# A change to a kernel

A Trainium2 kernel in raw Bass. Each change is traced through the code before it is run; then its result is given, and at the end why.

## The inputs

From the reference program:

~~~python
kernel_name = 'mk_seq_postln_d1_jaxref_r2_e5f0d8'
~~~

The reference program's inputs, by name, type and shape:

~~~text
L0_attn_x: float32 [2, 4096, 512]
L0_attn_h_filter: float32 [4, 512]
L0_attn_g_filter: float32 [4, 512]
L0_attn_h_synth: float32 [4, 512]
L0_attn_g_synth: float32 [4, 512]
L0_attn_norm_gamma: float32 [512]
L0_attn_norm_beta: float32 [512]
L0_ffn_w_gate: int32 [1536, 512]
L0_ffn_w_up: int32 [1536, 512]
L0_ffn_w_down: int32 [512, 1536]
~~~

## The kernel

This version passes the check below. Parts that the changes do not touch are left out, as marked.

~~~python
from contextlib import ExitStack
import concourse.bass as bass
from concourse import mybir
P = 128
BATCHES, SEQ, C = 2, 4096, 512
HID = 1536
NC = C // P
NH = HID // P
TOK = 1024
PER_BATCH = SEQ // TOK
ITERS = BATCHES * PER_BATCH
BLK = 512
SUBS = TOK // P
DSUB = BLK // P
M1 = TOK // 2
M2 = TOK // 4
XW = TOK + 6
LW = M1 + 2
QW = M2 + 3
HEAD = 32
LN_EPS = 1e-5
ATTN_EPS = 1e-6
X1_SCALE = 2048.0
H_SCALE = 0.125
WSCALE = 1.0 / 127.0
PIECES = 12
PW = HID
F32 = mybir.dt.float32
F16 = mybir.dt.float16
I32 = mybir.dt.int32
ALU = mybir.AluOpType
ACT = mybir.ActivationFunctionType
H0, G0, S0, T0 = 0, 4, 8, 12
S12, S01, S23, T12, T01, T23 = 16, 17, 18, 19, 20, 21
# ... lines 35 to 81 stand in the diff
        (THIS, "exp", 0)]
# ... lines 83 to 89 stand in the diff
                   if 0 <= _s - lag < DSUB]
N_HIGH1, N_LOW1, N_BAND2, N_SYN2, N_SYN1A, N_SYN1B, N_KEYS, N_BLOCKS = 8, 8, 7, 9, 5, 5, 5, 5
AHEAD = PER_BATCH + 1
RING = 4
CHUNK_HEADS = P // HEAD
def mixer_ffn(nc, x_tok, x_chan, taps, gamma, beta, edge, weights, identity, block_mask, head_mask, out):
    q_dram = nc.dram_tensor("q_scratch", [P, BATCHES, NC, SEQ // 4 + 3], F32, kind="Internal").ap()
    den_dram = nc.dram_tensor("den_scratch", [P, QW], F32, kind="Internal").ap()
    h2_dram = nc.dram_tensor("h2_scratch", [P, BATCHES, NC, SEQ // 4 + 3], F32, kind="Internal").ap()
    with ExitStack() as ctx:
        def sb(name, shape, dt=F32):
            return ctx.enter_context(nc.sbuf_tensor(name, shape, dt))
        def sem(name):
            return ctx.enter_context(nc.semaphore(name))
        w16 = sb("w16", [P, PIECES * PW], F16)
# ... lines 105 to 107 left out
        edge_sb = sb("edge_sb", [P, 2 * ITERS])
# ... lines 109 to 112 left out
        xa = sb("xa", [P, NC, XW])
        l1 = sb("l1", [P, NC, LW])
        l2 = sb("l2", [P, NC, M2])
        h2 = sb("h2", [P, NC, M2])
        keys = sb("keys", [P, NC, M2])
# ... lines 118 to 124 left out
        xb = sb("xb", [P, NC, XW])
        q_in = sb("q_in", [P, NC, QW])
        h2_in = sb("h2_in", [P, NC, QW])
        h1_mem = sb("h1_mem", [P, NC * LW])
        h1 = h1_mem[:, :].rearrange("p (c n) -> p c n", c=NC)
        kvt = h1_mem[:, 0:NC * 4 * P].rearrange("p (c n) -> p c n", c=NC)
        low = sb("low", [P, 2, LW])
# ... lines 132 to 135 left out
        x1 = sb("x1", [P, SUBS, C])
        junk = sb("junk", [P, C], F16)
        rs1 = sb("rs1", [P, SUBS, 5])
        rs2 = sb("rs2", [P, SUBS, 6])
# ... lines 140 to 163 left out
        l1_first, band2_first, low1_step, band2_step = (sem("l1_first"), sem("band2_first"), sem("low1_step"),
# ... lines 165 to 169 left out
        h1_first, low_first, high1_step = sem("h1_first"), sem("low_first"), sem("high1_step")
        den_ready, den_step, qk_ready, att_done = sem("den_ready"), sem("den_step"), sem("qk_ready"), sem("att_done")
        st_den, ld_att = sem("st_den"), [sem(f"ld_att{c}") for c in range(NC)]
        syn2_step, syn1a_step, syn1b_step = sem("syn2_step"), sem("syn1a_step"), sem("syn1b_step")
        s_ready, s_out, nmean1, s_squares, s_centred = (sem("s_ready"), sem("s_out"), sem("nmean1"),
# ... lines 175 to 188 left out
        def before(steps):
            def run(names, index, batch):
                for name, n in names:
                    if name in steps:
                        steps[name](index, batch, n)
# ... lines 194 to 196 left out
        def before_analyses(eng, steps):
            def analysis(a, batch=0):
                for which, name, n in OPEN:
                    if name not in steps:
                        continue
                    if which is THIS:
                        steps[name](a, batch, n)
                    elif not first(a):
                        steps[name](a - 1, 0, n)
            analysis(0)
            analysis(1)
            with eng.Fori(2, PER_BATCH) as a:
                analysis(a)
            analysis(PER_BATCH, 1)
        def first(index):
            return isinstance(index, int) and index == 0
        def closed_before(j, batch):
            return batch == 0 or (isinstance(j, int) and j == PER_BATCH)
        def iterations(eng, body):
# ... lines 216 to 219 left out
            with eng.Fori(PER_BATCH, ITERS - 1) as i:
                body(i, 1, False, False)
            body(ITERS - 1, 1, False, True)
        def beside(b, k, i, batch, analysis, last, steps):
            for which, name, n in BESIDE.get((b, k), []):
                if name not in steps:
                    continue
                if which is NOW:
                    steps[name](i, batch, n)
                elif which is NEXT and not (last and batch == 1):
                    steps[name](i + 1, batch + (1 if last and not analysis else 0), n)
                elif which is ANA and analysis:
                    steps[name](i + AHEAD, 1, n)
                elif which is LATE and batch == 0 and (name != "blocks" or not analysis):
                    steps[name](i + PER_BATCH, 1, n)
        block = ctx.enter_context(nc.Block())
        @block.sync
# ... lines 237 to 244 stand in the diff
                load_xa(a + 1, 2 * p + 1)
            def keys_store(a, batch, _):
                at = (a - PER_BATCH * batch) * M2 + 1
                hold(sp, band2_step, (a + 1) * NC * N_BAND2)
                sp.dma_start(h2_dram[:, batch, :, bass.ds(at, M2)], h2[:, :, :]).then_inc(st_h2, 16)
                hold(sp, keys_step, (a + 1) * N_KEYS)
                sp.dma_start(q_dram[:, batch, :, bass.ds(at, M2)], keys[:, :, :]).then_inc(st_q, 16)
            def load_xb(j):
                sp.dma_start(xb[:, :, :], x_chan[:, bass.ds(j, 1), :, :].rearrange("p a c n -> p (a c) n")
                             ).then_inc(ld_xb, 16)
            def load_bands(j, batch):
                at = (j - PER_BATCH * batch) * M2
                hold(sp, st_q, 16 * PER_BATCH * (batch + 1))
                hold(sp, st_h2, 16 * PER_BATCH * (batch + 1))
                sp.dma_start(q_in[:, :, :], q_dram[:, batch, :, bass.ds(at, QW)]).then_inc(ld_q, 16)
# ... lines 260 to 262 left out
            def norm3(j, batch, t):
# ... lines 264 to 266 left out
                for w, (x1_part, ready) in enumerate(((x1_hi, x1_hi_ready), (x1_lo, x1_lo_ready))):
                    hold(sp, ready, SUBS * j + t + 1)
                    sp.dma_start_transpose(x1_part[:, b, :, u * P:(u + 1) * P], x1_tok[:, u, w, :]
                                           ).then_inc(x1_turned[w][u], 16)
            def reload(j, batch, t):
                if isinstance(j, int) and j == ITERS - 1 and t >= 4:
# ... lines 273 to 275 left out
                load_xt(j + (t + 4) // SUBS, (t + 4) % SUBS)
            def dens(j, batch, _):
                hold(sp, den_step, 2 * (j + 1))
                sp.dma_start(den_dram[:, :], den[:, :]).then_inc(st_den, 16)
                hold(sp, st_den, 16 * (j + 1))
                for c in range(NC):
                    rows = den_dram[c * HEAD:c * HEAD + CHUNK_HEADS, :]
                    sp.dma_start(att[:, c, :], rows[:, None, :].to_broadcast([CHUNK_HEADS, HEAD, QW])
                                 ).then_inc(ld_att[c], 16)
            def load_weights(a, batch, _):
                if isinstance(a, int) and a == PER_BATCH:
                    return
                for n in range(3):
                    if not first(a):
                        hold(sp, w_cast, 3 * a)
                    sp.dma_start(stage[:, n * PW:(n + 1) * PW], weights[:, bass.ds((a * 3 + n) * PW, PW)]
# ... lines 292 to 298 stand in the diff
                    load_bands(0, 0)
                    for t in range(4):
                        load_xt(0, t)
# ... lines 302 to 308 stand in the diff
                load_xa(0, c)
            for dst, src in ((coef[:, :, 0:16], taps), (edge_sb[:, :], edge), (ident[:, :], identity),
                             (mask[:, :], block_mask), (head_of[:, :], head_mask), (gamma_b[:, :], gamma), (beta_b[:, :], beta)):
                sp.dma_start(dst, src).then_inc(ld_const, 16)
            hold(sp, set_dve, 1)
            for dram in (q_dram, h2_dram):
                for at, width in ((0, 1), (SEQ // 4 + 1, 2)):
                    sp.dma_start(dram[:, :, :, at:at + width], zeros[:, 0:8 * width].rearrange(
                        "p (b c w) -> p b c w", b=BATCHES, c=NC), allow_slow_non_contiguous=True
                        ).then_inc(zero_pads, 16)
            load_xb(0)
            before_analyses(sp, {**steps, "out1": out1, "weights": load_weights, "kv": first_bands})
            run(FIRST_MIX + FIRST_NORM, 0, 0)
            def store_out(B, t):
                hold(sp, out_done, DSUB * B + t + 1)
                sp.dma_start(out[bass.ds(B * BLK + t * P, P), :], z[:, t, :]).then_inc(st_out[t], 16)
            def body(i, batch, analysis, last):
                more = not (last and batch == 1)
                for b in range(2):
                    for k in range(NH + DSUB):
                        if (b, k) == (0, 0) and more:
# ... lines 330 to 335 stand in the diff
            iterations(sp, body)
            for t in range(DSUB):
                hold(sp, st_out[t], 16 * (2 * ITERS + 1))
        @block.tensor
        def _(pe):
            def turn(a, batch, c):
                bank = (ps_x, ps_y)[c % 2]
                if c == 0:
                    pe.wait_ge(keys_step, (a + 1) * N_KEYS - 1)
                    if batch == 1:
                        pe.wait_ge(s_out, SUBS * (a - PER_BATCH) + 6)
                    elif not first(a):
                        pe.wait_ge(kv_added, a)
                if c == 1 and batch == 1:
                    pe.wait_ge(den_step, 2 * (a - PER_BATCH + 1))
                if c >= 2:
                    pe.wait_ge(turn_out, NC * a + c - 1)
                for n, src in enumerate((keys[:, c, 0:P], keys[:, c, P:2 * P], l2[:, c, 0:P], l2[:, c, P:2 * P])):
                    mm = pe.transpose(bank[:, n * P:(n + 1) * P], src, ident[:, :])
                mm.then_inc(turned, 1)
            def kv(a, batch, _):
                pe.wait_ge(turn_out, NC * (a + 1))
                for c in range(NC):
                    for n in range(2):
                        mm = pe.matmul(ps_x[:, c * P:(c + 1) * P], kvt[:, c, n * P:(n + 1) * P],
                                       kvt[:, c, (2 + n) * P:(3 + n) * P], start=(n == 0), stop=(n == 1))
                mm.then_inc(kv_ready, 1)
            def dens(j, batch, _):
                pe.wait_ge(ld_q, 16 * (j + 1))
                pe.wait_ge(blocks_step, N_BLOCKS * (batch + 1))
                if closed_before(j, batch):
                    pe.wait_ge(turn_out, NC * (j + PER_BATCH))
# ... lines 368 to 370 left out
                mm.then_inc(den_ready, 1)
            def attend(j, batch, c):
                if c == 0:
                    if first(j):
                        pe.wait_ge(kv_added, PER_BATCH)
                    else:
                        pe.wait_ge(s_out, SUBS * j)
                else:
                    pe.wait_ge(att_done, NC * j + c)
                pe.matmul(ps_x[:, 0:QW], kv_blocks[:, c, :], q_in[:, c, :], start=True, stop=True
                          ).then_inc(qk_ready, 1)
            def norm1(j, batch, t):
                if t == 0:
                    pe.wait_ge(syn1b_step, N_SYN1B * NC * (j + 1))
                    pe.wait_ge(att_done, NC * (j + 1))
                else:
                    pe.wait_ge(s_out, SUBS * j + t)
                if t == 6 and batch == 0:
                    pe.wait_ge(kv_added, j + PER_BATCH + 1)
                for c in range(NC):
                    mm = pe.transpose(ps_x[:, c * P:(c + 1) * P], s_chan[:, c, t * P:(t + 1) * P], ident[:, :])
                mm.then_inc(s_ready, 1)
            steps = {"turn": turn, "kv": kv, "dens": dens, "attend": attend, "norm1": norm1}
            def gate_up(B, b, k):
                if k == 0:
                    for u in range(DSUB):
                        pe.wait_ge(x1_turned[0][u], 16 * (B + 1))
                        pe.wait_ge(x1_turned[1][u], 16 * (B + 1))
                for g in range(2):
                    pe.wait_ge((silu_done, h_mul)[g], NH * B + k + 1)
                    for c in range(NC):
                        w = w16[:, (g * NC + c) * PW + k * P:(g * NC + c) * PW + (k + 1) * P]
                        pe.matmul(ps_gu[k % 2][g][:, :], w, x1_hi[:, b, c, :], start=(c == 0), stop=False)
                        mm = pe.matmul(ps_gu[k % 2][g][:, :], w, x1_lo[:, b, c, :], start=False, stop=(c == NC - 1))
                    mm.then_inc((gate_ready, up_ready)[g], 1)
# ... lines 406 to 421 left out
            def body(i, batch, analysis, last):
                for b in range(2):
                    for k in range(NH):
                        gate_up(2 * i + b, b, k)
                        beside(b, k, i, batch, analysis, last, steps)
                    for t in range(DSUB):
                        beside(b, NH + t, i, batch, analysis, last, steps)
                        down(2 * i + b, t, range(NH // 2))
                        beside(b, NH + t + 0.5, i, batch, analysis, last, steps)
                        down(2 * i + b, t, range(NH // 2, NH))
            def conv1(a, batch, c):
                half = LW // 2
                pe.wait_ge(ld_xa[c], 16 * (a + 1))
                for n in range(2):
                    for k in range(4):
                        at = 2 * n * half + k
                        mm = pe.matmul(ps_gu[c - 2][n][:, 0:half], diag(8 * (c - 2) + k),
                                       xa[:, c, at:at + 2 * half - 1:2], start=(k == 0), stop=(k == 3))
                mm.then_inc(conv1_ready, 1)
            def conv2(a, batch, c):
                pe.wait_ge(low1_step, (2 * a + 2) * N_LOW1)
                for g in range(2):
                    for k in range(4):
                        mm = pe.matmul(ps_d[c - 2][:, g * M2:(g + 1) * M2], diag(8 * (c - 2) + 4 * g + k),
                                       l1[:, c, k:k + 2 * M2 - 1:2], start=(k == 0), stop=(k == 3))
                mm.then_inc(conv2_ready, 1)
            def h_conv(j, batch, c):
                half = LW // 2
                pe.wait_ge(ld_xb, 16)
                pe.wait_ge(l1_first, NC * PER_BATCH + c + 1)
                for n in range(2):
                    for k in range(4):
                        at = 2 * n * half + k
                        mm = pe.matmul(ps_gu[c - 2][n][:, 0:half], diag(8 * (c - 2) + 4 + k),
                                       xb[:, c, at:at + 2 * half - 1:2], start=(k == 0), stop=(k == 3))
# ... lines 457 to 459 left out
            before_analyses(pe, {**steps, "conv1": conv1, "conv2": conv2})
            run = before({**steps, "h_conv": h_conv})
# ... lines 462 to 465 left out
        def _(act):
            def first_tap(dst, src, c, tap, done):
                nc.scalar.activation(dst, src, ACT.Copy, scale=coef[:, c, tap:tap + 1]).then_inc(done, 1)
            def low1(a, batch, p):
                for c in (2 * p, 2 * p + 1):
                    act.wait_ge(ld_xa[c], 16 * (a + 1))
                    if c == 0 and not first(a):
                        act.wait_ge(band2_step, NC * N_BAND2 * a)
                    first_tap(l1[:, c, :], xa[:, c, 0:2 * LW - 1:2], c, H0, l1_first)
            def band2(a, batch, c):
                act.wait_ge(low1_step, (2 * a + c // 2 + 1) * N_LOW1)
# ... lines 477 to 480 left out
                first_tap(l2[:, c, :], l1[:, c, 0:2 * M2 - 1:2], c, H0, band2_first)
                first_tap(h2[:, c, :], l1[:, c, 0:2 * M2 - 1:2], c, G0, band2_first)
            def exp(a, batch, _):
                act.wait_ge(band2_step, NC * N_BAND2 * (a + 1))
                nc.scalar.activation(keys[:, :, :], keys[:, :, :], ACT.Exp).then_inc(exp_done, 1)
            def turn(a, batch, c):
                act.wait_ge(turned, NC * a + c + 1)
                if c == 0:
                    if batch == 1:
                        act.wait_ge(syn1a_step, N_SYN1A * NC * (a - PER_BATCH + 1))
# ... lines 491 to 493 left out
            def high1(j, batch, p):
                if p == 0:
                    act.wait_ge(ld_xb, 16 * (j + 1))
                    if not first(j):
                        act.wait_ge(syn1a_step, N_SYN1A * NC * j)
                    if closed_before(j, batch):
                        act.wait_ge(kv_ready, j + PER_BATCH)
                for c in (2 * p, 2 * p + 1):
                    first_tap(h1[:, c, :], xb[:, c, 0:2 * LW - 1:2], c, G0, h1_first)
            def synth2(j, batch, c):
                if c == 0:
                    act.wait_ge(ld_h2, 16 * (j + 1))
                if not (isinstance(j, int) and NC * j + c < 2):
                    act.wait_ge(syn1b_step, N_SYN1B * (NC * j + c - 1))
                u = M2 + 1
                first_tap(low[:, c % 2, 0:2 * u - 1:2], h2_in[:, c, 0:u], c, T01, low_first)
                first_tap(low[:, c % 2, 1:2 * u:2], h2_in[:, c, 0:u], c, T0, low_first)
            def norm1(j, batch, t):
                act.wait_ge(s_ready, SUBS * j + t + 1)
                nc.scalar.activation(x1[:, t, :], ps_x[:, :], ACT.Copy, accum_out=rs1[:, t, 0:1]).then_inc(s_out, 1)
            def norm1q(j, batch, t):
                act.wait_ge(nmean1, SUBS * j + t + 1)
                nc.scalar.activation(junk[:, :], x1[:, t, :], ACT.Square, bias=rs1[:, t, 1:2],
                                     accum_out=rs1[:, t, 2:3]).then_inc(s_squares, 1)
            def normq(j, batch, t):
                act.wait_ge(nmean2, SUBS * j + t + 1)
                nc.scalar.activation(junk[:, :], x1[:, t, :], ACT.Square, bias=rs2[:, t, 1:2],
                                     accum_out=rs2[:, t, 2:3]).then_inc(r_squares, 1)
            def normx(j, batch, t):
                act.wait_ge(shift2, SUBS * j + t + 1)
                act.wait_ge(r_squares, SUBS * j + t + 1)
# ... lines 525 to 528 left out
            early = {"low1": low1, "band2": band2, "high1": high1, "synth2": synth2, "norm1": norm1, "turn": turn}
            late = {"exp": exp, "norm1q": norm1q, "normq": normq, "normx": normx}
            def out1(a, batch, c):
                half = LW // 2
                act.wait_ge(conv1_ready, 2 * a + c - 1)
                nc.scalar.activation(l1[:, c, 0:half], ps_gu[c - 2][0][:, 0:half], ACT.Copy)
                nc.scalar.activation(l1[:, c, half:LW], ps_gu[c - 2][1][:, 0:half], ACT.Copy
                                     ).then_inc(l1_first, 1)
# ... lines 537 to 541 left out
            def cast_weights(a, batch, _):
                if isinstance(a, int) and a == PER_BATCH:
# ... lines 544 to 548 left out
            def first_high(a, batch, _):
                if isinstance(a, int) and a == PER_BATCH:
                    high1(0, 0, 0)
            def h_out(j, batch, c):
                half = LW // 2
                act.wait_ge(h_conv_ready, c - 1)
                nc.scalar.activation(h1[:, c, 0:half], ps_gu[c - 2][0][:, 0:half], ACT.Copy)
                nc.scalar.activation(h1[:, c, half:LW], ps_gu[c - 2][1][:, 0:half], ACT.Copy
                                     ).then_inc(h1_first, 1)
            act.wait_ge(coef_ready, 6)
            before_analyses(act, {**early, **late, "out1": out1, "out2": out2, "cast": cast_weights,
                                  "mix": first_high})
            run = before({**early, **late, "h_out": h_out})
# ... lines 562 to 570 left out
            def body(i, batch, analysis, last):
                for b in range(2):
                    B = 2 * i + b
                    for k in range(NH):
# ... lines 575 to 578 left out
                        beside(b, k, i, batch, analysis, last, early)
                        act.wait_ge(h_mul, NH * B + k + 3)
                        nc.scalar.activation(h_hi[:, k, :], h_f[:, k % RING, :], ACT.Copy).then_inc(hi_done, 1)
                        beside(b, k, i, batch, analysis, last, late)
                    for t in range(DSUB):
                        beside(b, NH + t, i, batch, analysis, last, early)
                        if t > 0:
                            square(B, t - 1)
                        beside(b, NH + t, i, batch, analysis, last, late)
                        if t > 0:
                            normalise(B, t - 1)
                        beside(b, NH + t + 0.5, i, batch, analysis, last, early)
                        beside(b, NH + t + 0.5, i, batch, analysis, last, late)
# ... lines 592 to 595 left out
        def _(pool):
# ... lines 597 to 604 left out
            def xbeta(j, batch, t):
# ... lines 606 to 608 left out
            def norm1(j, batch, t):
                pool.wait_ge(s_out, SUBS * j + t + 1)
                nc.gpsimd.tensor_tensor(rs1[:, t, 1:2], rs1[:, t, 0:1], minus_part[:, :], ALU.mult
                                        ).then_inc(nmean1, 1)
            def norm1q(j, batch, t):
                n = SUBS * j + t + 1
# ... lines 615 to 620 left out
            def normx(j, batch, t):
                n = SUBS * j + t + 1
# ... lines 623 to 626 left out
            def norm2(j, batch, t):
                pool.wait_ge(r_ready, SUBS * j + t + 1)
# ... lines 629 to 638 left out
            def normq(j, batch, t):
                scale_and_shift(rs2[:, t, :], SUBS * j + t + 1, r_squares, LN_EPS, X1_SCALE ** -2,
                                var2, rstd2, shift2)
            steps = {"norm1": norm1, "norm1q": norm1q, "xbeta": xbeta, "norm2": norm2, "normq": normq,
                    "normx": normx}
            before(steps)(FIRST_NORM, 0, 0)
            def body(i, batch, analysis, last):
                for b in range(2):
                    for k in range(NH + DSUB):
                        beside(b, k, i, batch, analysis, last, steps)
                        if k >= NH:
                            t = k - NH
                            n = DSUB * (2 * i + b) + t + 1
                            beside(b, k + 0.5, i, batch, analysis, last, steps)
# ... lines 653 to 659 left out
        def _(dve):
            V = nc.vector
            V.memset(zeros[:], 0.0).then_inc(set_dve, 1)
            V.memset(kv_sum[:], 0.0).then_inc(h_mul, 2)
            V.memset(z_sum[:], 0.0).then_inc(z_done, 2)
            dve.wait_ge(ld_const, 112)
            for dst, a, b in ((S12, S0 + 1, S0 + 2), (S01, S0, S0 + 1), (S23, S0 + 2, S0 + 3),
                              (T12, T0 + 1, T0 + 2), (T01, T0, T0 + 1), (T23, T0 + 2, T0 + 3)):
                V.tensor_tensor(coef[:, :, dst:dst + 1], coef[:, :, a:a + 1], coef[:, :, b:b + 1], ALU.add
                                ).then_inc(coef_ready, 1)
            dve.wait_ge(coef_ready, 6)
            for t in range(DSUB):
                V.memset(h_f[:, 0, t:t + 1], 0.0).then_inc(st_out[t], 16)
            V.memset(h_f[:, 1, 0:1], 0.0).then_inc(silu_done, 2)
            V.memset(h_f[:, 1, 1:2], 0.0).then_inc(lo_done, RING)
            def tap(acc, src, c, n, add=None):
                return V.scalar_tensor_tensor(out=acc, in0=src, scalar=coef[:, c, n:n + 1],
                                              in1=acc if add is None else add, op0=ALU.mult, op1=ALU.add)
# ... lines 678 to 697 stand in the diff
                dve.wait_ge(band2_first, 2 * (NC * a + c + 1))
                for k in range(1, 4):
                    for which, (band, g) in enumerate(((l2, H0), (h2, G0))):
                        if k > 1:
                            dve.wait_ge(band2_step, n + 2 * (k - 1) + which - 1)
                        tap(band[:, c, :], l1[:, c, k:k + 2 * M2 - 1:2], c, g + k).then_inc(band2_step, 1)
                dve.wait_ge(band2_step, n + 5)
                if c == 0 and not first(a):
                    dve.wait_ge(turned, NC * a)
                    dve.wait_ge(st_q, 16 * a)
                V.tensor_scalar(keys[:, c, :], l2[:, c, :], 0.0, None, ALU.min).then_inc(band2_step, 1)
            def keys_sum(a, batch, _):
                dve.wait_ge(exp_done, a + 1)
                for c in range(NC):
                    V.scalar_tensor_tensor(out=keys[:, c, :], in0=l2[:, c, :], scalar=0.0, in1=keys[:, c, :],
                                           op0=ALU.max, op1=ALU.add, accum_out=z_part[:, c:c + 1]
                                           ).then_inc(keys_step, 1)
                dve.wait_ge(keys_step, N_KEYS * a + NC)
                V.tensor_tensor(z_sum[:, :], z_sum[:, :], z_part[:, :], ALU.add).then_inc(keys_step, 1)
            def kv(a, batch, _):
                dve.wait_ge(kv_ready, a + 1)
                V.tensor_tensor(kv_sum[:, :], ps_x[:, :], kv_sum[:, :], ALU.add).then_inc(kv_added, 1)
            def blocks(a, batch, _):
                dve.wait_ge(kv_added, PER_BATCH * (batch + 1))
                V.tensor_tensor(kv_blocks[:, :, :], kv_sum[:, :].rearrange("p (c n) -> p c n", c=NC),
                                mask[:, None, :].to_broadcast([P, NC, P]), ALU.mult).then_inc(blocks_step, 1)
                dve.wait_ge(keys_step, N_KEYS * PER_BATCH * (batch + 1))
# ... lines 725 to 732 stand in the diff
                    dve.wait_ge(st_den, 16 * j)
                V.tensor_scalar(den[:, :], ps_y[:, 0:QW], ATTN_EPS, None, ALU.add).then_inc(den_step, 1)
                dve.wait_ge(den_step, 2 * j + 1)
                V.reciprocal(den[:, :], den[:, :]).then_inc(den_step, 1)
            def attend(j, batch, c):
                dve.wait_ge(qk_ready, NC * j + c + 1)
                dve.wait_ge(ld_att[c], 16 * (j + 1))
                V.tensor_tensor(att[:, c, :], ps_x[:, 0:QW], att[:, c, :], ALU.mult).then_inc(att_done, 1)
            def synth2(j, batch, c):
                n = (NC * j + c) * N_SYN2
                u = M2 + 1
                a_, h_ = att[:, c, :], h2_in[:, c, :]
                odd, even = low[:, c % 2, 0:2 * u - 1:2], low[:, c % 2, 1:2 * u:2]
                dve.wait_ge(low_first, 2 * (NC * j + c + 1))
                tap(even, h_[:, 1:1 + u], c, T12).then_inc(syn2_step, 1)
                tap(odd, h_[:, 1:1 + u], c, T23).then_inc(syn2_step, 1)
                dve.wait_ge(syn2_step, n + 1)
                tap(even, h_[:, 2:2 + u], c, T0 + 3).then_inc(syn2_step, 1)
                dve.wait_ge(att_done, NC * j + c + 1)
                dve.wait_ge(syn2_step, n + 2)
                tap(odd, a_[:, 0:u], c, S01).then_inc(syn2_step, 1)
                dve.wait_ge(syn2_step, n + 3)
                tap(even, a_[:, 0:u], c, S0).then_inc(syn2_step, 1)
                dve.wait_ge(syn2_step, n + 4)
                tap(odd, a_[:, 1:1 + u], c, S23).then_inc(syn2_step, 1)
                dve.wait_ge(syn2_step, n + 5)
                tap(even, a_[:, 1:1 + u], c, S12).then_inc(syn2_step, 1)
                dve.wait_ge(syn2_step, n + 7)
# ... lines 761 to 769 stand in the diff
                tap(even, h1[:, c, 0:M1], c, T0, xb[:, c, 3:3 + TOK - 1:2]).then_inc(syn1a_step, 1)
# ... lines 771 to 784 stand in the diff
                dve.wait_ge(syn1a_step, (NC * j + c + 1) * N_SYN1A)
# ... lines 786 to 795 stand in the diff
                V.scalar_tensor_tensor(out=x1[:, t, :], in0=x1[:, t, :], scalar=rs1[:, t, 1:2],
                                       in1=gamma_b[:, :], op0=ALU.add, op1=ALU.mult).then_inc(s_centred, 1)
                dve.wait_ge(s_centred, s + 1)
                dve.wait_ge(x_beta, s + 1)
                dve.wait_ge(rstd1, s + 1)
# ... lines 801 to 807 stand in the diff
                dve.wait_ge(l1_first, NC * a + c + 1)
                edges(l1[:, c, :], a).then_inc(low1_step, N_LOW1 // 2)
            def out2(a, batch, c):
                dve.wait_ge(band2_first, 2 * (NC * a + c + 1))
                V.tensor_scalar(keys[:, c, :], l2[:, c, :], 0.0, None, ALU.min).then_inc(band2_step, N_BAND2)
            def kv_add(a, batch, _):
                kv(a, batch, 0)
                if isinstance(a, int) and a == PER_BATCH - 1:
                    blocks(a, batch, 0)
                    dve.wait_ge(blocks_step, N_BLOCKS)
                    V.memset(kv_sum[:], 0.0).then_inc(sums_zero, 1)
                    V.memset(z_sum[:], 0.0).then_inc(sums_zero, 1)
# ... lines 820 to 826 stand in the diff
            before_analyses(dve, {**{name: steps[name] for name in steps if name != "kv"}, "out1": out1,
                                  "out2": out2, "kv_add": kv_add, "mix": first_high})
            run = before({**steps, "h_out": h_out})
            run(FIRST_MIX + FIRST_NORM, 0, 0)
            def body(i, batch, analysis, last):
                for b in range(2):
                    B = 2 * i + b
                    for k in range(NH):
                        n = NH * B + k
                        if k == 0:
                            beside(b, k, i, batch, analysis, last, steps)
                        dve.wait_ge(silu_done, n + 3)
                        dve.wait_ge(up_ready, n + 1)
                        V.scalar_tensor_tensor(out=h_f[:, k % RING, :], in0=ps_gu[k % 2][1][:, :],
                                               scalar=WSCALE * H_SCALE / X1_SCALE, in1=h_f[:, k % RING, :],
                                               op0=ALU.mult, op1=ALU.mult).then_inc(h_mul, 1)
                        if 0 < k < NH - 1:
                            beside(b, k, i, batch, analysis, last, steps)
# ... lines 845 to 847 left out
                        if k == NH - 1:
                            beside(b, k, i, batch, analysis, last, steps)
                    for t in range(DSUB):
                        n = DSUB * B + t
                        beside(b, NH + t, i, batch, analysis, last, steps)
                        beside(b, NH + t + 0.5, i, batch, analysis, last, steps)
# ... lines 854 to 860 left out
def kernel(L0_attn_x, L0_attn_h_filter, L0_attn_g_filter, L0_attn_h_synth, L0_attn_g_synth,
# ... lines 862 to 868 left out
    x_chan = np.stack([padded[:, j // PER_BATCH, :, j % PER_BATCH * TOK:j % PER_BATCH * TOK + XW]
                       for j in range(ITERS)], axis=1)
# ... lines 871 to 878 left out
    weights = np.ascontiguousarray(np.concatenate([wg, wu, wd], axis=1))
    edge = np.ones((P, ITERS, 2), np.float32)
    edge[:, 0::PER_BATCH, 0] = 0.0
    edge[:, PER_BATCH - 1::PER_BATCH, 1] = 0.0
    edge = edge.reshape(P, 2 * ITERS)
# ... lines 884 to 888 left out
    for name, a in (("x_tok", x.reshape(BATCHES * SEQ, C)), ("x_chan", x_chan), ("taps", taps), ("gamma", gamma), ("beta", beta),
                    ("edge", edge), ("weights", weights), ("identity", identity), ("block_mask", block_mask),
# ... lines 891 to 897 left out
~~~

## The check

Each version is built for the chip and then run in the instruction-level simulator with its race detector on. The run must end, and the outputs must be finite and agree with the reference within bounds. A version can fail by a data race, a semaphore race, a deadlock, NaN or inf, wrong values, a read of memory that it has not written, or a refusal by the build. The simulator fills memory that was never written with NaN and refuses most reads of bytes that still belong to an earlier tile. The race detector takes semaphore waits and drains, with what follows from them, as order. Queue order serves between TensorE's matmuls and transposes, except in the row-tile case below; on another engine it does not order a compute instruction's write after an earlier compute instruction's read, whatever the distance. It also counts as data races, when nothing orders them, two engines on one PSUM bank and 32-partition quadrant, reads included; two matmuls from different row tiles of one tiling mode into one bank and quadrant; and two Pool instructions in which different Q7 cores both read or both write the same 16 partitions, the cores being counted from each operand's start partition. A wait on an engine's compute instruction covers its earlier compute instructions. Most reads of SBUF or PSUM bytes last written under another tensor's name are refused, padding included.

## Change 1, to the kernel above

~~~diff
--- before.py
+++ after.py
@@ -35,47 +35,48 @@
 NCOEF = 22
 NEXT, NOW, ANA, LATE = "next iteration", "this iteration", "analysis", "close of the former analysis"
 BESIDE = {
-    (0, 0): [(NOW, "xbeta", 4), (NOW, "norm1", 4), (NOW, "norm1q", 4), (LATE, "keys", 0), (NEXT, "bands", 0),
-             (NOW, "xbeta", 5)],
-    (0, 1): [(NOW, "norm1", 5), (NOW, "norm1q", 5), (NOW, "norm2", 4), (NOW, "normq", 4),
-             (ANA, "low1", 0)],
-    (0, 2): [(NOW, "normx", 4), (NOW, "norm2", 5), (NOW, "normq", 5), (LATE, "turn", 0), (LATE, "turn", 1),
-             (ANA, "low1", 1)],
-    (0, 3): [(NOW, "normx", 5), (LATE, "turn", 2), (LATE, "turn", 3), (NOW, "norm3", 4)],
-    (0, 4): [(LATE, "kv", 0), (LATE, "blocks", 0), (NOW, "norm3", 5), (NOW, "reload", 4), (NOW, "xbeta", 6),
-             (NEXT, "high1", 0)],
-    (0, 5): [(NOW, "reload", 5), (NOW, "norm1", 6), (NOW, "norm1q", 6), (NOW, "xbeta", 7)],
-    (0, 6): [(NOW, "norm1", 7), (NOW, "norm1q", 7), (NOW, "norm2", 6), (NOW, "normq", 6), (NEXT, "high1", 1)],
-    (0, 7): [(NOW, "normx", 6), (NOW, "norm2", 7), (NOW, "normq", 7)],
-    (0, 8): [(NOW, "normx", 7), (NOW, "norm3", 6), (NEXT, "dens", 0)],
-    (0, 9): [(NOW, "norm3", 7), (NOW, "reload", 6)],
-    (0, 10): [(NOW, "reload", 7), (NEXT, "synth1a", 0)],
-    (0, 11): [(NEXT, "synth1a", 1)],
-    (0, 12): [(NEXT, "synth1a", 2)],
-    (0, 13): [(NEXT, "attend", 0), (NEXT, "synth2", 0)],
-    (0, 14): [(NEXT, "synth1a", 3)],
-    (0, 15): [(NEXT, "attend", 1), (NEXT, "synth2", 1)],
+    (0, 0): [(NOW, "xbeta", 4), (NOW, "norm1", 4), (NOW, "norm1q", 4), (LATE, "keys", 0), (NEXT, "bands", 0)],
+    (0, 1): [(NOW, "norm2", 4), (NOW, "normq", 4), (LATE, "turn", 0), (LATE, "turn", 1), (NOW, "xbeta", 5)],
+    (0, 2): [(LATE, "turn", 2), (LATE, "turn", 3), (NEXT, "high1", 0), (NOW, "normx", 4), (NEXT, "high1t", 0)],
+    (0, 3): [(LATE, "kv", 0), (NOW, "norm1", 5), (NOW, "norm1q", 5), (LATE, "blocks", 0), (NEXT, "high1t", 1),
+             (NOW, "norm3", 4)],
+    (0, 4): [(NOW, "norm2", 5), (NOW, "normq", 5), (NOW, "reload", 4)],
+    (0, 5): [(NOW, "xbeta", 6), (NOW, "norm1", 6), (NOW, "norm1q", 6), (NOW, "normx", 5), (NEXT, "high1t", 2)],
+    (0, 6): [(NOW, "norm2", 6), (NOW, "normq", 6), (NEXT, "high1", 1), (NOW, "norm3", 5)],
+    (0, 7): [(NOW, "reload", 5), (NOW, "xbeta", 7), (NOW, "norm1", 7), (NOW, "norm1q", 7), (NOW, "normx", 6),
+             (NEXT, "high1t", 3)],
+    (0, 8): [(NOW, "norm2", 7), (NOW, "normq", 7), (NOW, "norm3", 6), (NEXT, "high1t", 4)],
+    (0, 9): [(NOW, "reload", 6), (NOW, "normx", 7), (NEXT, "high1t", 5), (NEXT, "dens", 0)],
+    (0, 10): [(NOW, "norm3", 7), (NEXT, "synth1a", 0)],
+    (0, 11): [(NOW, "reload", 7), (NEXT, "synth1a", 1)],
+    (0, 12): [(NEXT, "synth1a", 2), (NEXT, "synth1a", 3)],
+    (0, 13): [(NEXT, "attend", 0), (NEXT, "synth2", 0), (NEXT, "synth1a", 4)],
+    (0, 14): [(NEXT, "synth1a", 5), (NEXT, "synth1a", 6)],
+    (0, 15): [(NEXT, "attend", 1), (NEXT, "synth2", 1), (NEXT, "synth1a", 7)],
     (1, 0): [(NEXT, "synth1b", 0)],
-    (1, 1): [(NEXT, "attend", 2), (NEXT, "synth2", 2)],
-    (1, 2): [(NEXT, "synth1b", 1)],
-    (1, 3): [(NEXT, "attend", 3), (NEXT, "synth2", 3)],
-    (1, 5): [(NEXT, "synth1b", 2), (NEXT, "xbeta", 0)],
-    (1, 6): [(NEXT, "xbeta", 1)],
-    (1, 7): [(NEXT, "synth1b", 3), (NEXT, "xbeta", 2)],
-    (1, 8): [(NEXT, "xbeta", 3), (NEXT, "norm1", 0), (NEXT, "norm1q", 0)],
-    (1, 9): [(NEXT, "norm1", 1), (NEXT, "norm1q", 1), (NEXT, "norm2", 0), (NEXT, "normq", 0)],
-    (1, 10): [(NEXT, "norm1", 2), (NEXT, "norm1q", 2), (NEXT, "normx", 0), (NEXT, "norm2", 1), (NEXT, "normq", 1)],
-    (1, 11): [(NEXT, "norm1", 3), (NEXT, "norm1q", 3), (NEXT, "normx", 1), (NEXT, "norm2", 2), (NEXT, "normq", 2),
-              (NEXT, "norm3", 0)],
-    (1, 12): [(NEXT, "normx", 2), (NEXT, "norm2", 3), (NEXT, "normq", 3), (ANA, "band2", 0), (NEXT, "norm3", 1),
-              (NEXT, "reload", 0)],
-    (1, 13): [(NEXT, "normx", 3), (ANA, "band2", 1), (NEXT, "norm3", 2), (NEXT, "reload", 1)],
-    (1, 14): [(NEXT, "norm3", 3), (NEXT, "reload", 2), (ANA, "band2", 2)],
-    (1, 15): [(NEXT, "reload", 3), (ANA, "band2", 3)],
-    (1, 15.5): [(ANA, "exp", 0)],
+    (1, 1): [(NEXT, "synth1b", 1), (NEXT, "attend", 2)],
+    (1, 2): [(NEXT, "synth2", 2)],
+    (1, 3): [(NEXT, "synth1b", 2), (NEXT, "attend", 3)],
+    (1, 4): [(NEXT, "synth1b", 3), (NEXT, "xbeta", 0)],
+    (1, 5): [(NEXT, "synth2", 3), (NEXT, "xbeta", 1)],
+    (1, 6): [(NEXT, "synth1b", 4), (NEXT, "synth1b", 5), (NEXT, "xbeta", 2)],
+    (1, 7): [(NEXT, "synth1b", 6), (NEXT, "synth1b", 7), (NEXT, "xbeta", 3)],
+    (1, 8): [(NEXT, "norm1", 0), (NEXT, "norm1q", 0), (ANA, "low1", 0), (ANA, "low1t", 0)],
+    (1, 9): [(NEXT, "norm2", 0), (NEXT, "normq", 0)],
+    (1, 10): [(NEXT, "norm1", 1), (NEXT, "norm1q", 1), (NEXT, "normx", 0), (ANA, "low1t", 1)],
+    (1, 11): [(NEXT, "norm1", 2), (NEXT, "norm1q", 2), (NEXT, "norm2", 1), (NEXT, "normq", 1), (NEXT, "norm3", 0)],
+    (1, 12): [(NEXT, "norm2", 2), (NEXT, "normq", 2), (NEXT, "normx", 1), (ANA, "low1t", 2), (NEXT, "reload", 0)],
+    (1, 12.5): [(NEXT, "norm1", 3), (NEXT, "norm1q", 3), (NEXT, "normx", 2), (ANA, "low1", 1), (ANA, "low1t", 3)],
+    (1, 13): [(NEXT, "norm2", 3), (NEXT, "normq", 3), (NEXT, "norm3", 1), (NEXT, "reload", 1), (ANA, "low1t", 4)],
+    (1, 13.5): [(NEXT, "normx", 3), (ANA, "low1t", 5)],
+    (1, 14): [(NEXT, "norm3", 2), (ANA, "band2", 0), (NEXT, "norm3", 3), (NEXT, "reload", 2)],
+    (1, 14.5): [(ANA, "band2", 1)],
+    (1, 15): [(ANA, "band2", 2), (NEXT, "reload", 3)],
+    (1, 15.5): [(ANA, "band2", 3), (ANA, "exp", 0)],
 }
 THEN, THIS = "former analysis", "this analysis"
-OPEN = [(THIS, "weights", 0), (THEN, "keys", 0), (THIS, "low1", 0), (THIS, "conv1", 2), (THIS, "out1", 2),
+OPEN = [(THIS, "weights", 0), (THEN, "keys", 0), (THIS, "low1", 0), (THIS, "low1t", 0), (THIS, "low1t", 1),
+        (THIS, "low1t", 2), (THIS, "conv1", 2), (THIS, "out1", 2),
         (THEN, "turn", 0), (THEN, "turn", 1), (THIS, "conv1", 3), (THIS, "out1", 3), (THEN, "turn", 2),
         (THEN, "turn", 3), (THIS, "band2", 0), (THIS, "band2", 1), (THIS, "conv2", 2), (THIS, "cast", 0),
         (THEN, "kv", 0), (THIS, "conv2", 3), (THEN, "kv_add", 0), (THIS, "mix", 0), (THIS, "out2", 2), (THIS, "out2", 3),
@@ -83,7 +84,7 @@
 FIRST_MIX = [("dens", 0), ("h_conv", 2), ("attend", 0), ("h_conv", 3)]
 for _c in range(NC):
     FIRST_MIX += [("synth2", _c)] + ([("attend", _c + 1)] if _c + 1 < NC else []) + \
-                 [("synth1a", _c), ("synth1b", _c)] + ([("h_out", _c + 2)] if _c < 2 else [])
+                 [(name, 2 * _c + n) for name in ("synth1a", "synth1b") for n in range(2)] + ([("h_out", _c + 2)] if _c < 2 else [])
 FIRST_NORM = [("xbeta", t) for t in range(DSUB)] + [(name, t) for t in range(DSUB) for name in ("norm1", "norm1q")]
 for _s in range(DSUB + 3):
     FIRST_NORM += [(name, _s - lag) for name, lag in (("norm2", 0), ("normq", 0), ("normx", 1), ("norm3", 1), ("reload", 1))
@@ -237,8 +238,9 @@
         def _(sp):
             def load_xa(a, c):
                 sp.dma_start(xa[:, c, :], x_chan[:, bass.ds(a, 1), c, :]).then_inc(ld_xa[c], 16)
-            def low1(a, batch, p):
-                if isinstance(a, int) and a == ITERS - 1:
+            def low1t(a, batch, n):
+                p = n // 3
+                if n % 3 < 2 or (isinstance(a, int) and a == ITERS - 1):
                     return
                 hold(sp, low1_step, (2 * a + p) * N_LOW1 + 6)
                 load_xa(a + 1, 2 * p)
@@ -292,7 +294,7 @@
                                  ).then_inc(ld_w[n], 16)
             def out1(a, batch, c):
                 if c == 3:
-                    low1(a, batch, 1)
+                    low1t(a, batch, 5)
             def first_bands(a, batch, _):
                 if isinstance(a, int) and a == PER_BATCH - 1:
                     hold(sp, zero_pads, 64)
@@ -302,7 +304,7 @@
             def next_bands(j, batch, _):
                 hold(sp, syn2_step, N_SYN2 * NC * j)
                 load_bands(j, batch)
-            steps = {"low1": low1, "keys": keys_store, "norm3": norm3, "reload": reload, "dens": dens,
+            steps = {"low1t": low1t, "keys": keys_store, "norm3": norm3, "reload": reload, "dens": dens,
                      "bands": next_bands}
             run = before(steps)
             for c in range(NC):
@@ -330,6 +332,7 @@
                             hold(sp, syn1a_step, N_SYN1A * NC * (i + 1))
                             load_xb(i + 1)
                         beside(b, k, i, batch, analysis, last, steps)
+                        beside(b, k + 0.5, i, batch, analysis, last, steps)
                         if k > NH:
                             store_out(2 * i + b, k - NH - 1)
                     store_out(2 * i + b, DSUB - 1)
@@ -678,20 +681,22 @@
             def edges(band, j):
                 return V.tensor_tensor(band[:, 0:LW:LW - 1], band[:, 0:LW:LW - 1],
                                        edge_sb[:, bass.ds(2 * j, 2)], ALU.mult)
-            def pair_taps(dst, src, p, g, j, first_done, step, base):
-                for k in range(1, 4):
-                    for u in range(2):
-                        c = 2 * p + u
-                        if k == 1:
-                            dve.wait_ge(first_done, NC * j + c + 1)
-                        else:
-                            dve.wait_ge(step, base + 2 * (k - 2) + u + 1)
-                        tap(dst[:, c, :], src[:, c, k:k + 2 * LW - 1:2], c, g + k).then_inc(step, 1)
+            def pair_tap(dst, src, p, k, g, j, first_done, step, base):
+                for u in range(2):
+                    c = 2 * p + u
+                    if k == 1:
+                        dve.wait_ge(first_done, NC * j + c + 1)
+                    else:
+                        dve.wait_ge(step, base + 2 * (k - 2) + u + 1)
+                    tap(dst[:, c, :], src[:, c, k:k + 2 * LW - 1:2], c, g + k).then_inc(step, 1)
+                if k < 3:
+                    return
                 for u in range(2):
                     dve.wait_ge(step, base + 5 + u)
                     edges(dst[:, 2 * p + u, :], j).then_inc(step, 1)
-            def low1(a, batch, p):
-                pair_taps(l1, xa, p, H0, a, l1_first, low1_step, (2 * a + p) * N_LOW1)
+            def low1t(a, batch, n):
+                p, k = n // 3, n % 3 + 1
+                pair_tap(l1, xa, p, k, H0, a, l1_first, low1_step, (2 * a + p) * N_LOW1)
             def band2(a, batch, c):
                 n = (NC * a + c) * N_BAND2
                 dve.wait_ge(low1_step, (2 * a + c // 2 + 1) * N_LOW1)
@@ -725,8 +730,9 @@
                 for c in range(NC):
                     V.tensor_scalar(z_heads[:, c, :], head_of[:, :], z_sum[:, c:c + 1], None, ALU.mult
                                     ).then_inc(blocks_step, 1)
-            def high1(j, batch, p):
-                pair_taps(h1, xb, p, G0, j, h1_first, high1_step, (2 * j + p) * N_HIGH1)
+            def high1t(j, batch, n):
+                p, k = n // 3, n % 3 + 1
+                pair_tap(h1, xb, p, k, G0, j, h1_first, high1_step, (2 * j + p) * N_HIGH1)
             def dens(j, batch, _):
                 dve.wait_ge(den_ready, j + 1)
                 if not first(j):
@@ -761,9 +767,16 @@
                 tap(even, a_[:, 2:2 + u], c, S0 + 3).then_inc(syn2_step, 1)
                 dve.wait_ge(syn2_step, n + 8)
                 edges(low[:, c % 2, :], j).then_inc(syn2_step, 1)
-            def synth1a(j, batch, c):
+            def synth1a(j, batch, half):
+                c, half = half // 2, half % 2
                 n = (NC * j + c) * N_SYN1A
                 even, odd = s_chan[:, c, 0:TOK - 1:2], s_chan[:, c, 1:TOK:2]
+                if half:
+                    dve.wait_ge(syn1a_step, n + 2)
+                    tap(odd, h1[:, c, 2:2 + M1], c, T23).then_inc(syn1a_step, 1)
+                    dve.wait_ge(syn1a_step, n + 3)
+                    tap(even, h1[:, c, 2:2 + M1], c, T0 + 3).then_inc(syn1a_step, 1)
+                    return
                 dve.wait_ge(high1_step, (2 * j + c // 2 + 1) * N_HIGH1)
                 if c == 0 and not first(j):
                     dve.wait_ge(s_ready, SUBS * j)
@@ -771,14 +784,17 @@
                 tap(odd, h1[:, c, 1:1 + M1], c, T01, xb[:, c, 4:4 + TOK - 1:2]).then_inc(syn1a_step, 1)
                 dve.wait_ge(syn1a_step, n + 1)
                 tap(even, h1[:, c, 1:1 + M1], c, T12).then_inc(syn1a_step, 1)
-                dve.wait_ge(syn1a_step, n + 2)
-                tap(odd, h1[:, c, 2:2 + M1], c, T23).then_inc(syn1a_step, 1)
-                dve.wait_ge(syn1a_step, n + 3)
-                tap(even, h1[:, c, 2:2 + M1], c, T0 + 3).then_inc(syn1a_step, 1)
-            def synth1b(j, batch, c):
+            def synth1b(j, batch, half):
+                c, half = half // 2, half % 2
                 n = (NC * j + c) * N_SYN1B
                 even, odd = s_chan[:, c, 0:TOK - 1:2], s_chan[:, c, 1:TOK:2]
                 lw = low[:, c % 2, :]
+                if half:
+                    dve.wait_ge(syn1b_step, n + 2)
+                    tap(even, lw[:, 1:1 + M1], c, S12).then_inc(syn1b_step, 1)
+                    dve.wait_ge(syn1b_step, n + 4)
+                    tap(even, lw[:, 2:2 + M1], c, S0 + 3).then_inc(syn1b_step, 1)
+                    return
                 dve.wait_ge(syn2_step, (NC * j + c + 1) * N_SYN2)
                 dve.wait_ge(syn1a_step, (NC * j + c) * N_SYN1A + 4)
                 tap(odd, lw[:, 1:1 + M1], c, S01).then_inc(syn1b_step, 1)
@@ -786,10 +802,6 @@
                 tap(even, lw[:, 0:M1], c, S0).then_inc(syn1b_step, 1)
                 dve.wait_ge(syn1b_step, n + 1)
                 tap(odd, lw[:, 2:2 + M1], c, S23).then_inc(syn1b_step, 1)
-                dve.wait_ge(syn1b_step, n + 2)
-                tap(even, lw[:, 1:1 + M1], c, S12).then_inc(syn1b_step, 1)
-                dve.wait_ge(syn1b_step, n + 4)
-                tap(even, lw[:, 2:2 + M1], c, S0 + 3).then_inc(syn1b_step, 1)
             def norm2(j, batch, t):
                 s = SUBS * j + t
                 dve.wait_ge(s_squares, s + 1)
@@ -801,7 +813,7 @@
                 V.scalar_tensor_tensor(out=x1[:, t, :], in0=x1[:, t, :], scalar=rs1[:, t, 4:5],
                                        in1=xt[:, t % 4, :], op0=ALU.mult, op1=ALU.add,
                                        accum_out=rs2[:, t, 0:1]).then_inc(r_ready, 1)
-            steps = {"low1": low1, "band2": band2, "keys": keys_sum, "kv": kv, "blocks": blocks, "high1": high1,
+            steps = {"low1t": low1t, "band2": band2, "keys": keys_sum, "kv": kv, "blocks": blocks, "high1t": high1t,
                      "dens": dens, "attend": attend, "synth2": synth2, "synth1a": synth1a, "synth1b": synth1b,
                      "norm2": norm2}
             def out1(a, batch, c):
@@ -820,7 +832,8 @@
                     dve.wait_ge(sums_zero, 2)
             def first_high(a, batch, _):
                 if isinstance(a, int) and a == PER_BATCH:
-                    high1(0, 0, 0)
+                    for n in range(3):
+                        high1t(0, 0, n)
             def h_out(j, batch, c):
                 dve.wait_ge(h1_first, c + 1)
                 edges(h1[:, c, :], j).then_inc(high1_step, N_HIGH1 // 2)
~~~

### Trace

1. The hunks, in order.
- `BESIDE`: a new timetable for every engine. "low1" moves from (0, 1)/(0, 2) to (1, 8)/(1, 12.5); the new names "low1t", "high1t" take one tap per slot; "synth1a" and "synth1b" become half steps 0 to 7; "turn", "kv", "norm1" 5 and "blocks" change slots.
- `OPEN`: adds "low1t" 0 to 2 after "low1" 0.
- `FIRST_MIX`: two halves per chunk of synth1a and synth1b.
- sync: `low1` becomes `low1t`, acting only at n % 3 == 2 (xa, ld_xa); `out1` calls `low1t(a, batch, 5)`; the steps dict is renamed; body gains `beside(b, k + 0.5, ...)`.
- vector: `pair_taps` becomes `pair_tap` (l1, h1, low1_step, high1_step); synth1a and synth1b split (s_chan, syn1a_step, syn1b_step); steps renamed; `first_high` loops three taps.
- No hunk touches the tensor, scalar or Pool functions. They keep their waits and receive a new order through `BESIDE`.

2. The opening. On vector, `OPEN` gives low1t 0, 1, 2 for p = 0, k = 1, 2, 3. With base = 16a, k = 1 waits on l1_first. k = 2 waits on base + 1 and base + 2, and k = 3 on base + 3 and base + 4. The edges wait base + 5 + u, and the return at `k < 3` skips them earlier. That is 6 + 2 = 8 increments, equal to N_LOW1, in the old order. Chunks 2 and 3 still come through out1 with N_LOW1 // 2 each. This closes at `edges(dst[:, 2 * p + u, :], j).then_inc(step, 1)`.

3. Sync in the opening. low1t with n = 0, 1 returns and n = 2 has p = 0, holding 16a + 6, after the six taps have read xa. `out1` at c = 3 passes n = 5, so p = 1, n % 3 = 2. Loads match the old `low1(a, batch, 1)`. Closed.

4. Do the split synth halves keep their chains? synth1a half 0 makes its first taps and waits n + 1; half 1 waits n + 2 and n + 3. synth1b half 0 makes odd, even, odd; half 1 waits n + 2 and n + 4. `FIRST_MIX` expands as 2c, 2c + 1 for synth1a, then for synth1b: the same instruction stream as before. `first_high` runs high1t 0, 1, 2 for j = 0, as the old high1(0, 0, 0) did. Nothing in the prelude changes order except names. Closed.

5. Iteration i = 0, the tensor engine. `body` runs gate_up(2i + b, b, k) and then `beside(b, k, ...)`, on one in-order stream. Its steps are turn, kv, dens, attend, norm1. `FIRST_NORM` has already issued norm1 for t = 0 to 3 of j = 0, so s_out reaches 4 at most.
- (0, 0): norm1 4. It waits `pe.wait_ge(s_out, SUBS * j + t)` = 4, writes ps_x, and increments s_ready to 5. ACT norm1 4 waits s_ready 5, reads ps_x, and s_out becomes 5.
- (0, 1): (LATE, "turn", 0). `beside` calls `steps[name](i + PER_BATCH, 1, n)`, so a = 4, batch = 1, c = 0.

6. What does turn 0 wait for? Inside `if c == 0:` it has `pe.wait_ge(keys_step, (a + 1) * N_KEYS - 1)` = 24, and then, batch being 1, `pe.wait_ge(s_out, SUBS * (a - PER_BATCH) + 6)` = 8·0 + 6 = 6. Keys are summed by vector at (0, 0), giving 25 increments after five analyses, so the first wait is met. The second needs six drained norm1 chunks, t = 0 to 5.

7. Where does chunk 5 stand now? The old table had (NOW, "norm1", 5) in (0, 1) and turn 0 in (0, 2), so six chunks came before turn 0 and the constant 6 fitted. The new table puts turn 0 at (0, 1), turns 2 and 3 at (0, 2), and norm1 5 at (0, 3), after kv. PE therefore stands at turn 0 with five chunks issued. It must see s_out = 6 before it can go on to norm1 5.

8. Can anything else raise s_out? The one printed increment is ACT's `nc.scalar.activation(x1[:, t, :], ps_x[:, :], ACT.Copy, accum_out=rs1[:, t, 0:1]).then_inc(s_out, 1)`. It stands behind `act.wait_ge(s_ready, SUBS * j + t + 1)`. For t = 5 that is s_ready >= 6, incremented only by PE's norm1 5. Might an unseen line give s_out an initial surplus? norm1 for t = 1, j = 0 waits s_out >= 1 as proof that ps_x was drained, and Pool's norm1 waits `SUBS * j + t + 1` before it reads rs1. A surplus would break both, so the count starts at 0. The cycle is: PE turn 0 → s_out 6 → ACT norm1 5 → s_ready 6 → PE norm1 5 → PE turn 0.

9. Could PE pass the wait out of order? The Trainium skill allows LDWEIGHTS to be pulled ahead of in-flight matmuls, but matmuls themselves start and complete in program order. A transpose is a matmul, so norm1 5 cannot run before turn 0. There is no way out.

10. How does the rest stop? PE never issues gate_up k = 2. ACT and vector run out of gate_ready and up_ready, and ACT's turn 0 waits on `turned`, which never comes. Sync waits on x1 chunks that vector cannot finish. Every iteration with batch 0 repeats the pattern, but the first never gets past it.

11. Other places, briefly. norm1 6 has `if t == 6 and batch == 0: pe.wait_ge(kv_added, ...)`, the guard against kv's use of ps_x. In the new order norm1 5 is the first chunk after kv and carries no such guard. If turn 0 had passed, norm1 5's transposes would overwrite ps_x, which vector's kv reads, with only s_out >= 5 as a wait. That would be a second fault, a possible data race, but it lies behind the stop.

12. Does any race come before the stop? Up to PE's (0, 1) the streams match the old ones apart from xbeta 5 on Pool, which moves one slot later and writes under its own waits (partly in lines left out). The moved low1 on ACT lies in b = 1, out of reach. Vector's high1t at (0, 2) needs up_ready for k = 2, which PE never gives. Nothing printed supplies an earlier fault.

13. Weighing. The cycle in steps 6 to 9 is certain on every schedule and is met at (0, 1) of the first iteration. The ps_x race in step 11 comes only afterwards. The forecast is that the run stops for ever, with PE waiting on s_out >= 6 while the chunk that would raise it stands behind that wait in PE's own stream.

Verdict before the run: it deadlocks (chance of passing: 3 in 100).

### Result

The version deadlocked.

~~~text
DeadlockException: Deadlock detected!
simulate(): machine quiescent with 14 timeline(s) still parked — deadlock:
  Core 0: ACT waits for PE, PE waits for ACT.
  The program has branches, so an instruction said to be still to come may never run.
  Core 0: ACT is stuck at I-12230 (FusedRegOps, just before kernel.py:496): turned (Sem133) is 16 and must be >= 17. PE I-1776 (Matmult, kernel.py:357) would add 1, but comes 3 instructions after I-1773, where PE is stuck; 11 more instructions would add to it.
  Core 0: PE is stuck at I-1773 (Matmult, kernel.py:357): s_out (Sem158) is 5 and must be >= 6. ACT I-5949 (Activation, kernel.py:516) adds 1 on each pass of its loop, and ACT is stuck in that loop at I-12230; 35 more instructions would add to it.
  Core 0: SP is stuck at I-336 (EventSemaphore, just before kernel.py:271): x1_hi_ready (Sem172) is 4 and must be >= 5. ACT I-6013 (Activation, kernel.py:528) would add 1, but comes 22 instructions after I-12230, where ACT is stuck; 35 mor
~~~

## Trying a fix

Steps 6 to 8 found it: s_out is 5 and must be >= 6 at kernel.py:357, where PE's turn 0 precedes norm1 5; ACT's `turned` 16 against 17 follows. Turn must count five chunks, and the guard of step 11 must move from norm1 6 to norm1 5.

~~~diff
--- before.py
+++ after.py
@@ -347,5 +347,5 @@
                     pe.wait_ge(keys_step, (a + 1) * N_KEYS - 1)
                     if batch == 1:
-                        pe.wait_ge(s_out, SUBS * (a - PER_BATCH) + 6)
+                        pe.wait_ge(s_out, SUBS * (a - PER_BATCH) + 5)
                     elif not first(a):
                         pe.wait_ge(kv_added, a)
@@ -389,5 +389,5 @@
                 else:
                     pe.wait_ge(s_out, SUBS * j + t)
-                if t == 6 and batch == 0:
+                if t == 5 and batch == 0:
                     pe.wait_ge(kv_added, j + PER_BATCH + 1)
                 for c in range(NC):
~~~

s_out 5 proves that norm1 4 is drained, so turn 0 may take ps_x. norm1 5 waits kv_added, so vector's kv has read ps_x. ACT's high1 at (0, 2) needs kv_ready from (0, 3), but gate_up k = 3 asks only for silu and multiply 1, so PE gets there. The remaining risk is the new order on Pool and ACT, whose waits are partly in left-out lines. Chance of passing: 82 in 100.

The patched version passed the check.

The run confirms the pair of edits; the patched version was not run on a chip. The patch cures the cycle and keeps the new timetable. The lowered constant still proves norm1 4 drained, and the moved guard keeps norm1 5 off ps_x until vector's kv has read it. That guard was not tested alone, so its need is argued, not proven. It gives up letting norm1 5 start before that read.

## Why change 1 failed

A wait cannot be met by an increment that itself depends on an instruction behind that wait in the same engine's program order. Here ACT makes the increment of s_out, behind its own turn 0, which waits for PE's turn 0, and its norm1 5 also needs the transposes of PE's norm1 5; both stand behind PE's wait. The rule comes from the code and the message. Before the change, slot (0, 1) held norm1 5 ahead of the turn in (0, 2), which kept the constant true. The Trainium skill's page on debugging hangs lists unsatisfiable semaphore waits as a cause, so a chip would hang too (not run).

The trace in hindsight. The forecast was right, and steps 6 to 8 decided it.

Step 10 is false in "x1 chunks that vector cannot finish": the message says ACT would add x1_hi_ready, behind the instruction where ACT is stuck. It also has ACT "run out of gate_ready", but the message parks ACT on turned. Nor can vector stop at up_ready there: it waits on hi_done for k = 1 first, and that copy never comes, because ACT is parked ahead of it in turn 0.

Step 12's "match the old ones apart from xbeta 5" holds only for what comes before slot (0, 1): norm1 5 and norm1q 5 left that slot, and turns 0 and 1 entered it.

The second fault of step 11 was never run. The patched version guards `t == 5`, and no run had the lowered constant without that guard. No deciding step rested on left-out lines alone: step 8 argues the start of s_out at 0 from printed waits.

To carry over. When a timetable of interleaved steps is reordered, recount each wait whose constant encodes how many steps come before it, and check which step is now the first to reuse a shared PSUM bank, since a guard tied to a fixed step number does not move with the table.
